# A change to a kernel

A Trainium2 kernel in raw Bass. Each change is traced through the code before it is run; then its result is given, and at the end why.

## The inputs

From the reference program:

~~~python
kernel_name = 'mk_adaln_d1_jaxref_r8_e971c3'
~~~

The reference program's inputs, by name, type and shape:

~~~text
L0_attn_x: float32 [1, 2048, 256]
L0_attn_w_qa: float32 [256, 96]
L0_attn_q_a_norm_w: float32 [96]
L0_attn_w_qb: float32 [96, 3072]
L0_attn_w_kva: float32 [256, 128]
L0_attn_kv_a_norm_w: float32 [64]
L0_attn_w_kvb: float32 [64, 4096]
L0_attn_w_o: float32 [2048, 256]
L0_ffn_w_gate: float32 [256, 8]
L0_ffn_wi_0: float32 [8, 256, 128]
L0_ffn_wi_1: float32 [8, 256, 128]
L0_ffn_wo: float32 [8, 128, 256]
L0_c: float32 [1, 256]
L0_wmod: float32 [256, 1536]
~~~

## The kernel

This version passes the check below. Parts that the changes do not touch are left out, as marked.

~~~python
import math
from contextlib import ExitStack
import numpy as np
import concourse.bass as bass
import concourse.mybir as mybir
F32 = mybir.dt.float32
F32R = mybir.dt.float32r
BF16 = mybir.dt.bfloat16
F16 = mybir.dt.float16
U32 = mybir.dt.uint32
ACT = mybir.ActivationFunctionType
ALU = mybir.AluOpType
AXX = mybir.AxisListType.X
P = 128
S, D = 2048, 256
H, QL, KVL = 16, 96, 64
DN, DR, DV = 128, 64, 128
E, M = 8, 128
NT = S // P
NP = H // 2
KD = D // P
BT = 4
NB = NT // BT
BW = BT * P
SCALE = 1.0 / math.sqrt(DN + DR)
# ... lines 26 to 32 stand in the diff
for _k, (_i, _h) in enumerate(ITEMS):
    FIRST.append(len(CHUNKS))
    for _c in range(_i // 4 + 1):
# ... lines 36 to 74 stand in the diff
    def sb(scope, name, shape, dt=F32):
        return scope.enter_context(nc.sbuf_tensor(name, shape, dt))
    def sem(name):
        return stack.enter_context(nc.semaphore(name))
    with stack:
# ... lines 80 to 86 stand in the diff
        neg_half = sb(stack, "neg_half", [P, 2 * BT])
        turnstile = sb(stack, "turnstile", [P, 1])
        attn = ExitStack()
        kt_a_hi = sb(attn, "kt_a_hi", [P, S], F32R)
        kt_a_lo = sb(attn, "kt_a_lo", [P, S], F32R)
        kt_b_hi = sb(attn, "kt_b_hi", [P, S], F32R)
        kt_b_lo = sb(attn, "kt_b_lo", [P, S], F32R)
        ql_hi = sb(attn, "ql_hi", [QL, S], F32R)
        ql_lo = sb(attn, "ql_lo", [QL, S], F32R)
        values = sb(attn, "values", [P, NT, 2 * KVL], F16)
        cos2 = sb(attn, "cos2", [P, S])
        sin2 = sb(attn, "sin2", [P, S])
        ident16 = sb(attn, "ident16", [P, P], BF16)
        mask16 = sb(attn, "mask16", [P, P], BF16)
        wq_dram = nc.dram_tensor("wq_parts", (2, NP + 1, QL, 3 * P), F32, kind="Internal").ap()
# ... lines 102 to 105 left out
def prepare(nc, sb, sem, k):
    bank, lat, ident, modc, gates, neg_half = k["bank"], k["lat"], k["ident"], k["modc"], k["gates"], k["neg_half"]
    turnstile = k["turnstile"]
    w_vo, wq_dram, values, ident16, mask16 = k["w_vo"], k["wq_dram"], k["values"], k["ident16"], k["mask16"]
    kt = [(k["kt_a_hi"], k["kt_a_lo"]), (k["kt_b_hi"], k["kt_b_lo"]), (k["ql_hi"], k["ql_lo"])]
    with ExitStack() as own:
        flat = lat[:, :, :].rearrange("p t n -> p (t n)")
        ends = np.cumsum([0, H * (DN + DR), H * (DN + DV), H * D, KD * 6 * D, NT * DR, NT * DR]).tolist()
        wqb, wkvb, wov, wm, ck, sk = (flat[:, a:b] for a, b in zip(ends[:-1], ends[1:]))
        wqb = wqb[0:QL].rearrange("p (h n) -> p h n", h=H)
        wkvb = wkvb[0:KVL].rearrange("p (h n) -> p h n", h=H)
        wov = wov.rearrange("p (h n) -> p h n", h=H)
        wm = wm.rearrange("p (k n) -> p k n", k=KD)
        ck = ck.rearrange("p (t n) -> p t n", t=NT)
        sk = sk.rearrange("p (t n) -> p t n", t=NT)
        xs = sb(own, "xs", [P, NT, D])
        wa = sb(own, "wa", [P, KD, QL + KVL + DR])
        qnw = sb(own, "qnw", [QL, 1])
        kvnw = sb(own, "kvnw", [KVL, 1])
        wqb_t = sb(own, "wqb_t", [P, H, QL])
        wk_t = sb(own, "wk_t", [P, H, KVL])
        wv_t = sb(own, "wv_t", [P, H, KVL])
# ... lines 128 to 135 left out
        junk = sb(own, "junk", [P, BT, QL + KVL])
# ... lines 137 to 144 left out
        n_kk = BT * (2 * KVL + DR)
        kk = gate_place[:, 0:n_kk].rearrange("p (t n) -> p t n", t=BT)
        krot = gate_place[:, n_kk:n_kk + BT * DR].rearrange("p (t n) -> p t n", t=BT)
# ... lines 148 to 157 left out
        def group_out(kind, g):
# ... lines 159 to 161 left out
            to = wk_t if kind == "k" else wv_t
            return to[:, 8 * g:8 * g + 8, :], bank[n][:, :].rearrange("p (h n) -> p h n", h=8)
        even, odd = (wqb.rearrange("p (g two) n -> p g two n", two=2)[:, :, :, DN:].rearrange(
            "p g two (i e) -> p g two i e", e=2)[:, :, :, :, e] for e in range(2))
        def pair_cols(w, at, e):
            return w[:, :, at:at + DR].rearrange("p g (i e) -> p g i e", e=2)[:, :, :, e]
        moves = []
        for at, hd in ((KVL, 0), (P, 1)):
            moves += [(at, 0, even[:, :, hd], 1.0), (at, 1, odd[:, :, hd], 1.0)]
        for at, hd in ((2 * P, 1), (2 * P + DR, 0)):
            moves += [(at, 0, odd[:, :, hd], -1.0), (at, 1, even[:, :, hd], 1.0)]
        def abs_view(w, g, hd):
            at = 0 if hd == 0 else P + DR
            return w[:, 4 * g:4 * g + 4, at:at + KVL], bank[g][0:QL, :].rearrange(
                "p (j two n) -> p j two n", two=2, n=KVL)[:, :, hd, :]
        with nc.Block() as block:
            @block.sync
            def _(sp):
                for kd in range(KD):
                    sp.dma_start(ccol[:, kd:kd + 1], k["c"][0, kd * P:kd * P + P].rearrange("(p a) -> p a", a=1)).then_inc(ld_mod, 16)
                sp.dma_start(wm, k["wmod"].rearrange("(k p) n -> p k n", p=P)).then_inc(ld_mod, 16)
                sp.dma_start(qnw[:, :], k["q_norm"].rearrange("(p a) -> p a", a=1)).then_inc(ld_qb, 16)
                sp.dma_start(wqb, k["w_qb"].rearrange("p (h n) -> p h n", h=H)).then_inc(ld_qb, 16)
                sp.dma_start(wa[:, :, 0:QL], k["w_qa"].rearrange("(k p) n -> p k n", p=P)).then_inc(ld_a, 16)
                sp.dma_start(wa[:, :, QL:], k["w_kva"].rearrange("(k p) n -> p k n", p=P)).then_inc(ld_a, 16)
                sp.dma_start(wov, k["w_o"].rearrange("(h p) n -> p h n", p=P)).then_inc(ld_o, 16)
                sp.wait_ge(wqh_ok, 4 + len(moves))
                sp.wait_ge(wql_ok, 4 + len(moves))
# ... lines 190 to 263 left out
            def _(dve):
# ... lines 265 to 310 left out
                with dve.Fori(0, NB) as b:
# ... lines 312 to 327 left out
                    for t in range(BT):
# ... lines 329 to 337 left out
                        to = krot[:, t, :].rearrange("p (i e) -> p i e", e=2)
                        for e in range(2):
                            dve.tensor_tensor(out=to[:, :, e], in0=swapped[:, :, 1 - e], in1=skt[:, :, e],
                                              op=ALU.mult).then_inc(kk_v, 1)
                    for n, (hi, lo) in enumerate(kt):
                        dve.wait_ge(hi_ok, b * 3 + n + 1)
                        rows = QL if n == 2 else P
                        at = bass.ds(b * BW, BW)
                        dve.tensor_tensor(out=lo[:, at], in0=bank[(6, 7, 0)[n]][0:rows, :], in1=hi[:, at].bitcast(F32),
                                          op=ALU.subtract).then_inc(lo_ok, 1)
            @block.tensor
            def _(pe):
                pe.wait_ge(ld_mod, 16 * (KD + 1))
                pe.wait_ge(silu_c, 1)
                for j, part in enumerate((0, 1, 3, 4)):
                    for kd in range(KD):
                        at = part * D + kd * P
                        for kk_ in range(KD):
                            last = pe.matmul(bank[0][:, j * KD + kd:j * KD + kd + 1], wm[:, kk_, at:at + P],
                                             csilu[:, kk_:kk_ + 1], start=(kk_ == 0), stop=(kk_ == KD - 1))
                last.then_inc(mod_mm, 1)
                pe.wait_ge(crep_ok, KD)
                for j, part in enumerate((2, 5)):
                    for kk_ in range(KD):
                        last = pe.matmul(bank[1][:, j * D:j * D + D], crep[:, kk_, :], wm[:, kk_, part * D:part * D + D],
                                         start=(kk_ == 0), stop=(kk_ == KD - 1))
                last.then_inc(mod_mm, 1)
# ... lines 365 to 368 left out
                for kind, g in groups:
                    n, step, rows, of = {"q": (g, 4, QL, wqb), "k": (4 + g, 8, KVL, wkvb), "v": (6 + g, 8, KVL, wkvb)}[kind]
                    at = DN if kind == "v" else 0
                    for j in range(step):
                        last = pe.transpose(bank[n][:, j * (BW // step):j * (BW // step) + rows],
                                            of[:, step * g + j, at:at + P], ident[0:rows, 0:rows])
                    last.then_inc(wt_mm, 1)
                pe.wait_ge(wt_a, 4)
                pe.wait_ge(wt_v, 4)
                for g in range(2):
                    for j in range(8):
                        last = pe.matmul(bank[g][0:QL, j * KVL:j * KVL + KVL], wqb_t[:, 8 * g + j, :], wk_t[:, 8 * g + j, :],
                                         start=True, stop=True)
                    last.then_inc(abs_mm, 1)
                pe.wait_ge(ld_o, 16)
                for n in range(NP // 2):
                    for j in range(4):
                        h = 4 * n + j
                        last = pe.matmul(bank[2 + n][(h % 2) * KVL:(h % 2) * KVL + KVL, (j // 2) * D:(j // 2) * D + D],
                                         wv_t[:, h, :], wov[:, h, :], start=True, stop=True)
                    last.then_inc(vo_mm, 1)
                pe.wait_ge(wql_ok, 4 + len(moves))
                pe.wait_ge(vo_ok, NP // 2)
                pe.wait_ge(ld_a, 32)
                with pe.Fori(0, NB) as b:
                    pe.wait_ge(xn_ok, b * BT + BT)
                    for kd in range(KD):
                        for t in range(BT):
                            last = pe.transpose(bank[kd][:, t * P:t * P + P], xn[:, t, kd * P:kd * P + P], ident[:, :])
                        last.then_inc(xt_mm, 1)
                    pe.wait_ge(ht_ok, b * KD + KD)
                    for t in range(BT):
                        for kd in range(KD):
                            last = pe.matmul(bank[2 + t][:, 0:QL + KVL + DR], ht[:, kd, t * P:t * P + P], wa[:, kd, :],
                                             start=(kd == 0), stop=(kd == KD - 1))
                        last.then_inc(a_mm, 1)
                    pe.wait_ge(kk_ok, b + 1)
                    for n, at in enumerate((0, KVL)):
                        for t in range(BT):
                            last = pe.transpose(bank[6 + n][:, t * P:t * P + P], kk[:, t, at:at + P], ident[:, :])
                        last.then_inc(kk_mm, 1)
                    for t in range(BT):
                        last = pe.transpose(bank[0][0:QL, t * P:t * P + P], qn[:, t, :], ident[:, :])
                    last.then_inc(kk_mm, 1)
def attend(nc, sb, sem, k):
    bank, lat, rowsum, ident, wq_dram, values = k["bank"], k["lat"], k["rowsum"], k["ident"], k["wq_dram"], k["values"]
    cos2, sin2, ident16, mask16 = k["cos2"], k["sin2"], k["ident16"], k["mask16"]
    kt_hi, kt_lo = (k["kt_a_hi"], k["kt_b_hi"]), (k["kt_a_lo"], k["kt_b_lo"])
    ql = (k["ql_hi"], k["ql_lo"])
    s_bank, t_bank, o_bank = bank[0:S_RING], bank[S_RING:S_RING + 2], bank[S_RING + 2]
    with ExitStack() as own:
        wq = [sb(own, f"wq_pair_{p}", [QL, 3 * P], F32R) for p in ("hi", "lo")]
        q_hi = sb(own, "q_hi", [P, 2, 2, BW], F32R)
        q_lo = sb(own, "q_lo", [P, 2, 2, BW], F32R)
        qf = sb(own, "qf", [P, 2, BW])
        qs = sb(own, "qs", [P, BW])
        probs = sb(own, "probs", [P, P_RING, BW])
        pt = sb(own, "pt", [P, PT_RING, BW])
        pt_lo = sb(own, "pt_lo", [P, PT_RING, BW], F16)
        mx = sb(own, "mx", [P, MX_RING, 4])
        nmx = sb(own, "nmx", [P, MX_RING])
        shift = sb(own, "shift", [P, MX_RING])
        wq_in = sem("wq_in")
        q_sum = sem("q_sum")
        q_hi_ok = sem("q_hi_ok")
        q_lo_ok = sem("q_lo_ok")
        sc_done = sem("sc_done")
        chunk_max = sem("chunk_max")
        row_max = sem("row_max")
        max_ok = sem("max_ok")
        exp_done = sem("exp_done")
        use_done = sem("use_done")
        bank_read = {e: sem(f"bank_read_{e}") for e in "av"}
        low_ok = {e: sem(f"low_ok_{e}") for e in "vp"}
        pv_done = sem("pv_done")
# ... lines 444 to 488 stand in the diff
                sp.wait_ge(wq_in, 32 * (NP + 1))
# ... lines 490 to 569 stand in the diff
                                dve.wait_ge(use_done, hp * NU + (BASE_USES + u + 1))
                                dve.wait_ge(pv_done, hp * NC + (CREDIT + s - PT_RING + 1))
                                dve.tensor_copy(full, bank_of(u)[:, 0:n * P]).then_inc(bank_read["v"], 1)
                            if low_on_vector(s):
# ... lines 574 to 591 stand in the diff
                pe.sem_inc(pv_done, CREDIT)
# ... lines 593 to 620 stand in the diff
                    wait_read(pe, hp, u - 2)
                    for j in range(n):
                        last = pe.transpose(bank_of(u)[:, j * P:j * P + P], probs[:, s % P_RING, j * P:j * P + P], ident[:, :])
                    last.then_inc(use_done, 1)
                def weigh(hp, s):
                    item, c, n = CHUNKS[s]
                    e = "v" if low_on_vector(s) else "p"
                    pe.wait_ge(low_ok[e], hp * LOWS[e] + lows(e, s + 1))
                    if s == FIRST[item]:
                        pe.wait_ge(sum_read, hp * NI + (item + 1))
                    for j in range(n):
                        key = 4 * c + j
                        high = cut(pt[:, s % PT_RING, j * P:j * P + P])
                        end = s == FIRST[item + 1] - 1 and j == n - 1
                        pe.matmul(o_bank[:, 0:2 * KVL], high, values[:, key, :], start=(c == 0 and j == 0), stop=False)
# ... lines 636 to 664 stand in the diff
    bank, lat, rowsum, ident, gates = k["bank"], k["lat"], k["rowsum"], k["ident"], k["gates"]
    modc, neg_half, w_vo, turnstile = k["modc"], k["neg_half"], k["w_vo"], k["turnstile"]
    with ExitStack() as own:
        xs = sb(own, "xs_again", [P, NT, D])
        wi = [sb(own, f"wi_{n}", [P, KD, E, M]) for n in range(2)]
        wo = sb(own, "wo_sb", [P, E, D])
        wg = sb(own, "wg", [P, KD, E])
        den = sb(own, "den", [P, BT, H])
        rden = sb(own, "rden", [P, BT, H])
        lat_n = sb(own, "lat_n", [P, 2, H, KVL])
        lat_t = sb(own, "lat_t", [P, 2, NP, P])
        y = sb(own, "y", [P, BT, D])
        stats = sb(own, "stats2", [P, BT, 6])
# ... lines 678 to 680 left out
        ht = sb(own, "ht2", [P, KD, BW])
# ... lines 682 to 694 left out
        silu = sb(own, "silu", [P, 2, BW])
        inner = sb(own, "inner", [P, 2, BW])
# ... lines 697 to 700 left out
        with nc.Block() as block:
            @block.sync
            def _(sp):
                sp.dma_start(xs[:, :, :], k["x"].rearrange("a (t p) d -> p (a t) d", p=P)).then_inc(q["x2_in"], 16)
                sp.dma_start(wg[:, :, :], k["w_gate"].rearrange("(k p) e -> p k e", p=P)).then_inc(q["wg_in"], 16)
                sp.dma_start(wo[:, :, :], k["wo"].rearrange("e p d -> p e d")).then_inc(q["wo_in"], 16)
                for n, w in enumerate(("wi_0", "wi_1")):
                    for kd in range(KD):
                        sp.dma_start(wi[n][:, kd], k[w].rearrange("e (k p) m -> k p e m", p=P)[kd]).then_inc(q["wi_in"], 16)
                rows = k["out"].rearrange("a (t p) d -> p (a t) d", p=P)
                with sp.Fori(0, NB) as b:
                    sp.wait_ge(q["down_read"], b * (BT * E) + BT * E)
                    sp.dma_start(rows[:, bass.ds(b * BT, BT), :], y[:, :, :]).then_inc(q["out_ok"], 16)
                sp.wait_ge(q["out_ok"], 16 * NB)
            @block.gpsimd
            def _(pool):
# ... lines 717 to 720 left out
                for e in range(E):
                    pool.tensor_tensor(out=wo[:, e, :], in0=wo[:, e, :], in1=gates[:, 1, :], op=ALU.mult).then_inc(q["wo_ok"], 1)
                with pool.Fori(0, NB) as b:
# ... lines 724 to 726 left out
            def _(act):
                with act.Fori(0, NB) as b:
                    for t in range(BT):
                        for half in range(2):
# ... lines 731 to 733 left out
                            act.activation(lat_t[:, t % 2, 4 * half:4 * half + 4, :],
                                           bank[half][:, :].rearrange("p (j n) -> p j n", n=P), ACT.Copy).then_inc(q["latt_ok"], 1)
                    for kd in range(KD):
                        act.wait_ge(q["xt2_mm"], b * KD + (kd + 1))
                        act.activation(ht[:, kd, :], bank[4 + kd][:, :], ACT.Identity, scale=modc[:, 3, kd:kd + 1],
                                       bias=modc[:, 2, kd:kd + 1]).then_inc(q["ht2_ok"], 1)
                    act.wait_ge(q["gap_ok"], b + 1)
                    act.activation(ratio[:, :], gap[:, :], ACT.Exp).then_inc(q["ratio_ok"], 1)
                    for e in range(E):
                        act.wait_ge(q["up_mm"], b * E + (e + 1))
                        if e >= 2:
                            act.wait_ge(q["inner_ok"], b * E + (e - 1))
                        act.activation(silu[:, e % 2, :], bank[(0, 6)[e % 2]][:, :], ACT.Silu).then_inc(q["silu_ok"], 1)
            @block.vector
            def _(dve):
# ... lines 749 to 755 stand in the diff
                    dve.wait_ge(q["rden_ok"], b + 1)
                    for t in range(BT):
                        if t >= 2:
                            dve.wait_ge(q["latt_mm"], b * 8 + (2 * t - 2))
                        dve.tensor_tensor(out=lat_n[:, t % 2], in0=lat[:, bass.ds(b * BT + t, 1), :].rearrange(
                            "p a (h n) -> p (a h) n", h=H), in1=rden[:, t, :].unsqueeze(2).to_broadcast([P, H, KVL]),
                            op=ALU.mult).then_inc(q["latn_ok"], 1)
                    with_x = xs[:, bass.ds(b * BT, BT), :]
                    for t in range(BT):
                        dve.wait_ge(q["att_mm"], b * BT + (t + 1))
                        dve.tensor_tensor(out=y[:, t, :], in0=bank[2 + t % 2][:, 0:D], in1=with_x[:, t, :],
                                          op=ALU.add).then_inc(q["y_ok"], 1)
# ... lines 768 to 775 left out
                    dve.tensor_scalar(rstd[:, :], mv[:, :, 1], LN_EPS, None, ALU.add).then_inc(q["var2_ok"], 1)
                    dve.wait_ge(q["rstd2_ok"], b + 1)
                    for t in range(BT):
                        dve.tensor_scalar(xn[:, t, :], y[:, t, :], mv[:, t, 0:1], rstd[:, t:t + 1], ALU.subtract,
                                          ALU.mult).then_inc(q["xn2_ok"], 1)
# ... lines 781 to 787 left out
                    dve.tensor_tensor(out=gap[:, :], in0=top[:, :, 1], in1=top[:, :, 0], op=ALU.subtract).then_inc(q["gap_ok"], 1)
# ... lines 789 to 793 left out
                    dve.tensor_scalar(total[:, :], ratio[:, :], 1.0, None, ALU.add).then_inc(q["tot_ok"], 1)
# ... lines 795 to 797 left out
                    dve.tensor_tensor(out=second_w[:, :], in0=ratio[:, :], in1=first_w[:, :], op=ALU.mult).then_inc(q["w2_ok"], 1)
                    dve.wait_ge(q["topf_ok"], b + 1)
                    dve.wait_ge(q["w2_ok"], b + 1)
                    for t in range(BT):
                        for n, (to, w) in enumerate(((route, first_w), (route2, second_w))):
                            dve.tensor_scalar(to[:, t, :], placesf[:, :], top_f[:, t, n:n + 1], w[:, t:t + 1], ALU.is_equal,
                                              ALU.mult).then_inc(q["route_a"], 1)
                    dve.wait_ge(q["route_a"], b * (2 * BT) + 2 * BT)
                    dve.tensor_tensor(out=route[:, :, :], in0=route[:, :, :], in1=route2[:, :, :], op=ALU.add).then_inc(q["route_ok"], 1)
                    dve.wait_ge(q["route_ok"], b + 1)
                    for e in range(E):
                        dve.wait_ge(q["silu_ok"], b * E + (e + 1))
                        dve.tensor_tensor(out=inner[:, e % 2, :], in0=silu[:, e % 2, :], in1=bank[(1, 7)[e % 2]][:, :],
                                          op=ALU.mult).then_inc(q["inner_ok"], 1)
                        for t in range(BT):
                            dve.wait_ge(q["down_mm"], b * (BT * E) + (BT * e + t + 1))
                            dve.scalar_tensor_tensor(out=y[:, t, :], in0=bank[2 + t][:, 0:D], scalar=route[:, t, e:e + 1],
                                                     in1=y[:, t, :], op0=ALU.mult, op1=ALU.add).then_inc(q["down_read"], 1)
                    dve.wait_ge(q["out_ok"], b * 16 + 16)
            @block.tensor
            def _(pe):
# ... lines 819 to 821 left out
                with pe.Fori(0, NB) as b:
                    def flip(t):
                        pe.wait_ge(q["latn_ok"], b * BT + (t + 1))
                        flat = lat_n[:, t % 2].rearrange("p h n -> p (h n)")
                        for half in range(2):
                            if t >= 1:
                                pe.wait_ge(q["latt_ok"], b * 8 + (2 * t - 1 + half))
                            for j in range(4):
                                at = (4 * half + j) * P
                                last = pe.transpose(bank[half][:, j * P:j * P + P], flat[:, at:at + P], ident[:, :])
                            last.then_inc(q["latt_mm"], 1)
                    def project(t):
# ... lines 834 to 836 left out
                        for g in range(NP):
                            last = pe.matmul(bank[2 + t % 2][:, 0:D], lat_t[:, t % 2, g, :], w_vo[:, g, :], start=(g == 0),
                                             stop=(g == NP - 1))
                        last.then_inc(q["att_mm"], 1)
# ... lines 841 to 844 left out
                    for kd in range(KD):
                        for t in range(BT):
                            last = pe.transpose(bank[4 + kd][:, t * P:t * P + P], xn[:, t, kd * P:kd * P + P], ident[:, :])
                        last.then_inc(q["xt2_mm"], 1)
                    pe.wait_ge(q["ht2_ok"], b * KD + KD)
                    for t in range(BT):
                        for kd in range(KD):
                            last = pe.matmul(bank[3][:, t * E:t * E + E], ht[:, kd, t * P:t * P + P], wg[:, kd, :],
                                             start=(kd == 0), stop=(kd == KD - 1))
                    last.then_inc(q["lg_mm"], 1)
                    def up(e):
                        if e >= 2:
                            pe.wait_ge(q["inner_ok"], b * E + (e - 1))
                        for n in range(2):
                            for kd in range(KD):
                                last = pe.matmul(bank[((0, 6)[e % 2], (1, 7)[e % 2])[n]][:, :], wi[n][:, kd, e, :], ht[:, kd, :],
                                                 start=(kd == 0), stop=(kd == KD - 1))
                        last.then_inc(q["up_mm"], 1)
# ... lines 863 to 872 left out
                            pe.matmul(bank[2 + t][:, 0:D], inner[:, e % 2, t * P:t * P + P], wo[:, e, :], start=True,
                                      stop=True).then_inc(q["down_mm"], 1)
NAMES = ["L0_attn_x", "L0_attn_w_qa", "L0_attn_q_a_norm_w", "L0_attn_w_qb", "L0_attn_w_kva", "L0_attn_kv_a_norm_w",
         "L0_attn_w_kvb", "L0_attn_w_o", "L0_ffn_w_gate", "L0_ffn_wi_0", "L0_ffn_wi_1", "L0_ffn_wo", "L0_c", "L0_wmod"]
def rotary_tables():
    inv = (np.float32(1.0) / np.float32(10000.0) ** (np.arange(0, DR, 2, dtype=np.float32) / np.float32(DR))).astype(np.float32)
    freqs = np.outer(np.arange(S, dtype=np.float32), inv).astype(np.float32)
    emb = np.concatenate((freqs, freqs), -1)
    return np.cos(emb).astype(np.float32), np.sin(emb).astype(np.float32)
def kernel(**inputs):
    import concourse.bacc as bacc
    from concourse.bass_utils import run_bass_kernel_spmd
# ... lines 885 to 891 stand in the diff
    out = nc.dram_tensor("out_0", (1, S, D), F32, kind="ExternalOutput").ap()
    adaln_block_kernel(nc, *args, out)
    result = run_bass_kernel_spmd(nc, [arrays], core_ids=[0])
    return result.results[0]["out_0"]
~~~

## The check

Each version is built for the chip and then run in the instruction-level simulator with its race detector on. The run must end, and the outputs must be finite and agree with the reference within bounds. A version can fail by a data race, a semaphore race, a deadlock, NaN or inf, wrong values, a read of memory that it has not written, or a refusal by the build. The simulator fills memory that was never written with NaN and refuses most reads of bytes that still belong to an earlier tile.

## Change 1, to the kernel above

~~~diff
--- before.py
+++ after.py
@@ -26,7 +26,8 @@
 LN_EPS, RMS_EPS = 1e-5, 1e-6
 MASKED = -1.0e30
 P_SHIFT = 10 * math.log(2.0)
-ITEMS = [(i, h) for i in range(NT) for h in range(2)]
+NG = NT // BT
+ITEMS = [(g + NG * j, h) for g in range(NG) for j in (3, 0, 2, 1) for h in range(2)]
 NI = len(ITEMS)
 CHUNKS = []
 FIRST = []
@@ -36,39 +37,41 @@
         CHUNKS.append((_k, _c, min(4, _i + 1 - 4 * _c)))
 NC = len(CHUNKS)
 FIRST.append(NC)
-S_RING, P_RING, PT_RING, MX_RING = 5, 8, 5, 8
+S_RING, P_RING, PT_RING, MX_RING = 5, 5, 5, 8
 assert NC % S_RING == NC % P_RING == NC % PT_RING == NI % MX_RING == 0
 CREDIT = 32
-PREP_ROUND = {8 * c + 1: c for c in range(4)}
-PREP_READS = (2, 2, 1)
+AHEAD, BEHIND = S_RING - 1, 3
+STEPS = range(NC + BEHIND)
+PREP = {FIRST[2 * BT * c]: c for c in range(NG)}
+PART_STEPS = (0, 2, 4)
+ADD_STEPS = (6, 7)
+PREP_READS = ({"v": 1, "a": 1}, {"v": 1, "a": 1}, {"v": 1})
 def evac_on_vector(s):
     return s % 4 == 3
 def low_on_vector(s):
     return s % 4 == 1
-ROUNDS = range(NI + 2)
-def chunks_of(item):
-    return list(range(FIRST[item], FIRST[item + 1])) if 0 <= item < NI else []
+def prep_at(s, steps):
+    return [(c, n) for start, c in PREP.items() for n, after in enumerate(steps) if start + after == s]
 USES = []
-for _r in ROUNDS:
-    USES += [("t", s) for s in chunks_of(_r - 1)]
-    if _r in PREP_ROUND:
-        USES += [("q", PREP_ROUND[_r], part) for part in range(len(PREP_READS))]
+for _s in range(NC):
+    USES += [("q", c, part) for c, part in prep_at(_s, PART_STEPS)] + [("t", _s)]
 NU = len(USES)
 assert NU % 2 == 0
 USE = {u: n for n, u in enumerate(USES)}
-def reader(u):
+def readers(u):
     if u[0] == "q":
-        return "v", PREP_READS[u[2]]
-    return ("v" if evac_on_vector(u[1]) else "a"), 1
+        return PREP_READS[u[2]]
+    return {"v" if evac_on_vector(u[1]) else "a": 1}
 def reads(e, n):
-    return sum(steps for who, steps in map(reader, USES[:n]) if who == e)
+    return sum(readers(u).get(e, 0) for u in USES[:n])
 READS = {e: reads(e, NU) for e in "av"}
-BASE_READS = {"a": CREDIT, "v": CREDIT + sum(PREP_READS)}
+FIRST_READS = {e: sum(r.get(e, 0) for r in PREP_READS) for e in "av"}
+BASE_READS = {e: CREDIT + FIRST_READS[e] for e in "av"}
 BASE_USES = CREDIT + len(PREP_READS)
 def lows(e, n):
     return sum(low_on_vector(s) == (e == "v") for s in range(n))
 LOWS = {e: lows(e, NC) for e in "vp"}
-MANY = [s for s in range(NC) if len(chunks_of(CHUNKS[s][0])) > 1]
+MANY = [s for s in range(NC) if ITEMS[CHUNKS[s][0]][0] >= 4]
 def adaln_block_kernel(nc, x, w_qa, q_norm, w_qb, w_kva, kv_norm, w_kvb, w_o, w_gate, wi_0, wi_1, wo, c, wmod,
                        cos_t, sin_t, cos_k, sin_k, out):
     stack = ExitStack()
@@ -80,7 +83,7 @@
         bank = [stack.enter_context(nc.psum_tensor(f"bank{n}", [P, BW], F32)) for n in range(8)]
         lat = sb(stack, "lat", [P, NT, H * KVL])
         w_vo = sb(stack, "w_vo", [P, NP, D])
-        rowsum = sb(stack, "rowsum", [P, NT, H, 4])
+        rowsum = sb(stack, "rowsum", [P, NT, H + 2, 4])
         ident = sb(stack, "ident", [P, P])
         gates = sb(stack, "gates", [P, 2, D])
         modc = sb(stack, "modc", [P, 4, KD])
@@ -444,45 +447,47 @@
         sum_read = sem("sum_read")
         zeroed = sem("zeroed")
         def wait_read(eng, hp, n):
-            e, steps = reader(USES[n % NU])
-            before = reads(e, n % NU) - (READS[e] if n < 0 else 0)
-            eng.wait_ge(bank_read[e], hp * READS[e] + (BASE_READS[e] + before + steps))
+            for e, steps in readers(USES[n % NU]).items():
+                before = reads(e, n % NU) - (READS[e] if n < 0 else 0)
+                eng.wait_ge(bank_read[e], hp * READS[e] + (BASE_READS[e] + before + steps))
         def bank_of(use):
             return t_bank[use % 2]
-        def query_products(pe, c, part, use):
+        def by_group(a, g):
+            return a[:, :].rearrange("p (t g n) -> p g t n", g=NG, n=P)[:, g]
+        def query_products(pe, g, part, use):
             w = [wq[p][:, part * P:part * P + P] for p in range(2)]
-            x = [ql[p][:, c * BW:c * BW + BW] for p in range(2)]
+            x = [by_group(ql[p], g) for p in range(2)]
+            to = bank_of(use)[:, :].rearrange("p (t n) -> p t n", n=P)
             for n, (a, b) in enumerate(((0, 0), (0, 1), (1, 0))):
-                last = pe.matmul(bank_of(use)[:, :], w[a], x[b], start=(n == 0), stop=(n == 2))
+                last = pe.matmul(to, w[a], x[b], start=(n == 0), stop=(n == 2))
             last.then_inc(use_done, 1)
-        def query_rotation(dve, c, use, done, read):
-            at = slice(c * BW, c * BW + BW)
-            for part, rot, rest in ((0, slice(DR, P), slice(0, DR)), (1, slice(0, DR), slice(DR, P))):
-                dve.wait_ge(use_done, done + part + 1)
-                of = bank_of(use + part)
-                dve.tensor_tensor(out=qf[rot, part, :], in0=of[rot, :], in1=cos2[rot, at], op=ALU.mult).then_inc(bank_read["v"], 1)
-                dve.tensor_copy(qf[rest, part, :], of[rest, :]).then_inc(bank_read["v"], 1)
-            dve.wait_ge(use_done, done + 3)
-            dve.tensor_tensor(out=qs[:, :], in0=bank_of(use + 2)[:, :], in1=sin2[:, at], op=ALU.mult).then_inc(bank_read["v"], 1)
-            dve.wait_ge(bank_read["v"], read)
-            for hd, rot in ((0, slice(DR, P)), (1, slice(0, DR))):
-                dve.tensor_tensor(out=qf[rot, hd, :], in0=qf[rot, hd, :], in1=qs[rot, :], op=ALU.add).then_inc(q_sum, 1)
-        def query_high(act, c, n):
-            for hd in range(2):
-                act.wait_ge(q_sum, n * 2 + (hd + 1))
-                act.activation(q_hi[:, c % 2, hd, :], qf[:, hd, :], ACT.Copy).then_inc(q_hi_ok, 1)
-        def query_low(pool, c, n):
-            for hd in range(2):
-                pool.wait_ge(q_hi_ok, n * 2 + (hd + 1))
-                pool.tensor_tensor(out=q_lo[:, c % 2, hd, :], in0=qf[:, hd, :], in1=q_hi[:, c % 2, hd, :].bitcast(F32),
-                                   op=ALU.subtract).then_inc(q_lo_ok, 1)
+        ROT, PLAIN = (slice(DR, P), slice(0, DR)), (slice(0, DR), slice(DR, P))
+        def query_cosine(dve, g, part, use):
+            at = slice(g * BW, g * BW + BW)
+            if part < 2:
+                rot = ROT[part]
+                dve.tensor_tensor(out=qf[rot, part, :], in0=bank_of(use)[rot, :], in1=cos2[rot, at],
+                                  op=ALU.mult).then_inc(bank_read["v"], 1)
+            else:
+                dve.tensor_tensor(out=qs[:, :], in0=bank_of(use)[:, :], in1=sin2[:, at], op=ALU.mult).then_inc(bank_read["v"], 1)
+        def query_plain(act, part, use):
+            act.activation(qf[PLAIN[part], part, :], bank_of(use)[PLAIN[part], :], ACT.Copy).then_inc(bank_read["a"], 1)
+        def query_sum(dve, hd):
+            dve.tensor_tensor(out=qf[ROT[hd], hd, :], in0=qf[ROT[hd], hd, :], in1=qs[ROT[hd], :], op=ALU.add).then_inc(q_sum, 1)
+        def query_high(act, g, hd, n):
+            act.wait_ge(q_sum, n * 2 + (hd + 1))
+            act.activation(q_hi[:, g % 2, hd, :], qf[:, hd, :], ACT.Copy).then_inc(q_hi_ok, 1)
+        def query_low(pool, g, hd, n):
+            pool.wait_ge(q_hi_ok, n * 2 + (hd + 1))
+            pool.tensor_tensor(out=q_lo[:, g % 2, hd, :], in0=qf[:, hd, :], in1=q_hi[:, g % 2, hd, :].bitcast(F32),
+                               op=ALU.subtract).then_inc(q_lo_ok, 1)
         with nc.Block() as block:
             @block.sync
             def _(sp):
                 for part in range(2):
                     sp.dma_start(wq[part][:, :].bitcast(F32), wq_dram[part, 0]).then_inc(wq_in, 16)
                 with sp.Fori(0, NP) as hp:
-                    sp.wait_ge(use_done, hp * NU + (BASE_USES + USE["q", 2, 2] + 1))
+                    sp.wait_ge(use_done, hp * NU + (BASE_USES + USE["q", NG - 2, 2] + 1))
                     for part in range(2):
                         sp.dma_start(wq[part][:, :].bitcast(F32),
                                      wq_dram[part, bass.ds(hp + 1, 1)].rearrange("g p n -> (g p) n")).then_inc(wq_in, 16)
@@ -490,80 +495,104 @@
             @block.gpsimd
             def _(pool):
                 pool.memset(rowsum[:, :, :, :], 0.0).then_inc(zeroed, 1)
-                query_low(pool, 0, 0)
+                for hd in range(2):
+                    query_low(pool, 0, hd, 0)
                 with pool.Fori(0, NP) as hp:
-                    for r in ROUNDS:
-                        for s in chunks_of(r - 1):
-                            if not low_on_vector(s):
-                                wait_read(pool, hp, USE["t", s])
-                                full = pt[:, s % PT_RING, 0:CHUNKS[s][2] * P]
-                                pool.tensor_tensor(out=pt_lo[:, s % PT_RING, 0:CHUNKS[s][2] * P], in0=full, in1=cut(full),
-                                                   op=ALU.subtract).then_inc(low_ok["p"], 1)
-                        if r in PREP_ROUND:
-                            c = PREP_ROUND[r]
-                            query_low(pool, (c + 1) % 4, hp * 4 + (c + 1))
+                    for step in range(1, NC + 1):
+                        s = step - 1
+                        if not low_on_vector(s):
+                            wait_read(pool, hp, USE["t", s])
+                            full = pt[:, s % PT_RING, 0:CHUNKS[s][2] * P]
+                            pool.tensor_tensor(out=pt_lo[:, s % PT_RING, 0:CHUNKS[s][2] * P], in0=full, in1=cut(full),
+                                               op=ALU.subtract).then_inc(low_ok["p"], 1)
+                        for c, hd in prep_at(step - 2, ADD_STEPS):
+                            query_low(pool, (c + 1) % NG, hd, hp * NG + (c + 1))
             @block.scalar
             def _(act):
                 act.sem_inc(exp_done, CREDIT)
                 act.sem_inc(bank_read["a"], CREDIT)
                 act.wait_ge(zeroed, 1)
-                query_high(act, 0, 0)
-                def exponentials(hp, s):
-                    item, c, n = CHUNKS[s]
+                for part in range(2):
+                    act.wait_ge(use_done, CREDIT + part + 1)
+                    query_plain(act, part, part - 3)
+                for hd in range(2):
+                    query_high(act, 0, hd, 0)
+                def exponentials(turn, s):
+                    item, c, n = CHUNKS[s % NC]
                     i, h = ITEMS[item]
-                    act.wait_ge(max_ok, hp * NI + (item + 1))
-                    u = USE["t", (s - P_RING) % NC] - (NU if s < P_RING else 0)
-                    act.wait_ge(use_done, hp * NU + (BASE_USES + u + 1))
+                    ahead = s // NC
+                    act.wait_ge(max_ok, turn * NI + (ahead * NI + item + 1))
+                    u = USE["t", (s - P_RING) % NC] + ((s - P_RING) // NC) * NU
+                    act.wait_ge(use_done, turn * NU + (BASE_USES + u + 1))
                     act.activation(probs[:, s % P_RING, 0:n * P], s_bank[s % S_RING][:, 0:n * P], ACT.Exp,
                                    bias=shift[:, item % MX_RING:item % MX_RING + 1],
-                                   accum_out=rowsum[:, i, bass.ds(hp * 2 + h, 1), c]).then_inc(exp_done, 1)
+                                   accum_out=rowsum[:, i, bass.ds(turn * 2 + (2 * ahead + h), 1), c]).then_inc(exp_done, 1)
                 def evacuate(hp, s):
                     u, n = USE["t", s], CHUNKS[s][2]
                     act.wait_ge(use_done, hp * NU + (BASE_USES + u + 1))
                     act.wait_ge(pv_done, hp * NC + (CREDIT + s - PT_RING + 1))
                     act.activation(pt[:, s % PT_RING, 0:n * P], bank_of(u)[:, 0:n * P], ACT.Copy).then_inc(bank_read["a"], 1)
+                with act.Fori(0, 1) as start:
+                    for s in range(BEHIND):
+                        exponentials(start, s)
                 with act.Fori(0, NP) as hp:
-                    for r in ROUNDS:
-                        moves = [s for s in chunks_of(r - 1) if not evac_on_vector(s)]
-                        for s in moves[:2]:
-                            evacuate(hp, s)
-                        moves = moves[2:]
-                        for s in chunks_of(r):
-                            exponentials(hp, s)
-                            if moves:
-                                evacuate(hp, moves.pop(0))
-                        for s in moves:
-                            evacuate(hp, s)
-                        if r in PREP_ROUND:
-                            c = PREP_ROUND[r]
-                            query_high(act, (c + 1) % 4, hp * 4 + (c + 1))
+                    for step in STEPS:
+                        if step >= BEHIND:
+                            exponentials(hp, step)
+                        if 1 <= step <= NC and not evac_on_vector(step - 1):
+                            evacuate(hp, step - 1)
+                        for c, part in prep_at(step - 1, PART_STEPS):
+                            if part < 2:
+                                use = USE["q", c, part]
+                                act.wait_ge(use_done, hp * NU + (BASE_USES + use + 1))
+                                act.wait_ge(q_lo_ok, hp * (2 * NG) + (2 * (c + 1)))
+                                query_plain(act, part, use)
+                        for c, hd in prep_at(step - 1, ADD_STEPS):
+                            query_high(act, (c + 1) % NG, hd, hp * NG + (c + 1))
             @block.vector
             def _(dve):
                 dve.sem_inc(bank_read["v"], CREDIT)
                 dve.sem_inc(sum_read, 1)
-                query_rotation(dve, 0, -3, CREDIT, BASE_READS["v"])
-                def maximum(hp, item):
-                    n_chunks, slot = len(chunks_of(item)), item % MX_RING
-                    for s in chunks_of(item):
-                        _, c, n = CHUNKS[s]
-                        of = s_bank[s % S_RING][:, 0:n * P]
-                        dve.wait_ge(sc_done, hp * NC + (s + 1))
-                        if n_chunks > 1:
-                            dve.tensor_reduce(out=mx[:, slot, c:c + 1], in_=of, axis=AXX, op=ALU.max).then_inc(chunk_max, 1)
-                        else:
-                            dve.tensor_reduce(out=nmx[:, slot:slot + 1], in_=of, axis=AXX, op=ALU.max,
-                                              negate=True).then_inc(row_max, 1)
+                for part in range(3):
+                    dve.wait_ge(use_done, CREDIT + part + 1)
+                    query_cosine(dve, 0, part, part - 3)
+                dve.wait_ge(bank_read["v"], BASE_READS["v"])
+                dve.wait_ge(bank_read["a"], BASE_READS["a"])
+                for hd in range(2):
+                    query_sum(dve, hd)
+                def maximum(turn, s):
+                    item, c, n = CHUNKS[s % NC]
+                    ahead, slot = s // NC, item % MX_RING
+                    n_chunks = FIRST[item + 1] - FIRST[item]
+                    of = s_bank[s % S_RING][:, 0:n * P]
+                    dve.wait_ge(sc_done, turn * NC + (s + 1))
                     if n_chunks > 1:
-                        dve.wait_ge(chunk_max, hp * len(MANY) + (MANY.index(FIRST[item + 1] - 1) + 1))
+                        dve.tensor_reduce(out=mx[:, slot, c:c + 1], in_=of, axis=AXX, op=ALU.max).then_inc(chunk_max, 1)
+                    else:
+                        dve.tensor_reduce(out=nmx[:, slot:slot + 1], in_=of, axis=AXX, op=ALU.max, negate=True).then_inc(row_max, 1)
+                    if c < n_chunks - 1:
+                        return
+                    if n_chunks > 1:
+                        dve.wait_ge(chunk_max, turn * len(MANY) + (ahead * len(MANY) + MANY.index(s % NC) + 1))
                         dve.tensor_reduce(out=nmx[:, slot:slot + 1], in_=mx[:, slot, 0:n_chunks], axis=AXX, op=ALU.max,
                                           negate=True).then_inc(row_max, 1)
-                    dve.wait_ge(row_max, hp * NI + (item + 1))
+                    dve.wait_ge(row_max, turn * NI + (ahead * NI + item + 1))
                     dve.tensor_scalar(shift[:, slot:slot + 1], nmx[:, slot:slot + 1], P_SHIFT, None, ALU.add).then_inc(max_ok, 1)
+                with dve.Fori(0, 1) as start:
+                    for s in range(AHEAD):
+                        maximum(start, s)
                 with dve.Fori(0, NP) as hp:
-                    for r in ROUNDS:
-                        if r < NI:
-                            maximum(hp, r)
-                        for s in chunks_of(r - 1):
+                    for step in STEPS:
+                        if step < NC:
+                            maximum(hp, step + AHEAD)
+                        if step >= BEHIND and step - BEHIND + 1 in FIRST:
+                            i, h = ITEMS[CHUNKS[step - BEHIND][0]]
+                            dve.wait_ge(pv_done, hp * NC + (CREDIT + step - BEHIND + 1))
+                            dve.tensor_reduce(out=lat[:, i, bass.ds(hp * (2 * KVL) + h * KVL, KVL)],
+                                              in_=o_bank[:, 0:2 * KVL].rearrange("p (a n) -> p n a", a=2), axis=AXX,
+                                              op=ALU.add).then_inc(sum_read, 1)
+                        if 1 <= step <= NC:
+                            s = step - 1
                             u, n = USE["t", s], CHUNKS[s][2]
                             full = pt[:, s % PT_RING, 0:n * P]
                             if evac_on_vector(s):
@@ -574,18 +603,15 @@
                                 wait_read(dve, hp, u)
                                 dve.tensor_tensor(out=pt_lo[:, s % PT_RING, 0:n * P], in0=full, in1=cut(full),
                                                   op=ALU.subtract).then_inc(low_ok["v"], 1)
-                        if r >= 2:
-                            i, h = ITEMS[r - 2]
-                            dve.wait_ge(pv_done, hp * NC + (CREDIT + FIRST[r - 1]))
-                            dve.tensor_reduce(out=lat[:, i, bass.ds(hp * (2 * KVL) + h * KVL, KVL)],
-                                              in_=o_bank[:, 0:2 * KVL].rearrange("p (a n) -> p n a", a=2), axis=AXX,
-                                              op=ALU.add).then_inc(sum_read, 1)
-                        if r in PREP_ROUND:
-                            c = PREP_ROUND[r]
-                            use = USE["q", c, 0]
-                            dve.wait_ge(q_lo_ok, hp * 8 + (2 * (c + 1)))
-                            read = hp * READS["v"] + (BASE_READS["v"] + reads("v", use + 3))
-                            query_rotation(dve, (c + 1) % 4, use, hp * NU + (BASE_USES + use), read)
+                        for c, part in prep_at(step - 1, PART_STEPS):
+                            use = USE["q", c, part]
+                            dve.wait_ge(q_lo_ok, hp * (2 * NG) + (2 * (c + 1)))
+                            dve.wait_ge(use_done, hp * NU + (BASE_USES + use + 1))
+                            query_cosine(dve, (c + 1) % NG, part, use)
+                        for c, hd in prep_at(step, ADD_STEPS):
+                            for part in (hd, 2):
+                                wait_read(dve, hp, USE["q", c, part])
+                            query_sum(dve, hd)
             @block.tensor
             def _(pe):
                 pe.sem_inc(use_done, CREDIT)
@@ -593,28 +619,30 @@
                 pe.wait_ge(wq_in, 32)
                 for part in range(3):
                     if part == 2:
-                        pe.wait_ge(bank_read["v"], CREDIT + PREP_READS[0])
+                        for e in "av":
+                            pe.wait_ge(bank_read[e], CREDIT + PREP_READS[0][e])
                     query_products(pe, 0, part, part - 3)
-                pe.wait_ge(bank_read["v"], BASE_READS["v"])
-                def scores(hp, item):
+                for e in "av":
+                    pe.wait_ge(bank_read[e], BASE_READS[e])
+                def scores(turn, s):
+                    item, c, n = CHUNKS[s % NC]
                     i, h = ITEMS[item]
-                    tok = (i % 4) * P
-                    q = [w[:, (i // 4) % 2, h, tok:tok + P] for w in (q_hi, q_lo)]
-                    if i % 4 == 0 and h == 0:
-                        pe.wait_ge(q_lo_ok, hp * 8 + (2 * (i // 4) + 2))
-                    for s in chunks_of(item):
-                        _, c, n = CHUNKS[s]
-                        to = s_bank[s % S_RING]
-                        cols = max(n * P, 2 * P)
-                        at = slice(c * BW, c * BW + cols)
-                        keys = [kt_hi[h][:, at], kt_lo[h][:, at]]
-                        last_chunk = s == FIRST[item + 1] - 1
-                        pe.wait_ge(exp_done, hp * NC + (CREDIT + s - S_RING + 1))
-                        for m, (a, b) in enumerate(((0, 0), (0, 1), (1, 0))):
-                            last = pe.matmul(to[:, 0:cols], q[a], keys[b], start=(m == 0), stop=(m == 2 and not last_chunk))
-                        if last_chunk:
-                            last = pe.matmul(to[:, (n - 1) * P:n * P], ident16[:, :], mask16[:, :], start=False, stop=True)
-                        last.then_inc(sc_done, 1)
+                    ahead, g = s // NC, i % NG
+                    tok = (i // NG) * P
+                    q = [w[:, g % 2, h, tok:tok + P] for w in (q_hi, q_lo)]
+                    if item % (2 * BT) == 0 and c == 0:
+                        pe.wait_ge(q_lo_ok, turn * (2 * NG) + (ahead * 2 * NG + 2 * g + 2))
+                    to = s_bank[s % S_RING]
+                    cols = max(n * P, 2 * P)
+                    at = slice(c * BW, c * BW + cols)
+                    keys = [kt_hi[h][:, at], kt_lo[h][:, at]]
+                    diagonal = s % NC == FIRST[item + 1] - 1
+                    pe.wait_ge(exp_done, turn * NC + (CREDIT + s - S_RING + 1))
+                    for m, (a, b) in enumerate(((0, 0), (0, 1), (1, 0))):
+                        last = pe.matmul(to[:, 0:cols], q[a], keys[b], start=(m == 0), stop=(m == 2 and not diagonal))
+                    if diagonal:
+                        last = pe.matmul(to[:, (n - 1) * P:n * P], ident16[:, :], mask16[:, :], start=False, stop=True)
+                    last.then_inc(sc_done, 1)
                 def transpose(hp, s):
                     u, n = USE["t", s], CHUNKS[s][2]
                     pe.wait_ge(exp_done, hp * NC + (CREDIT + s + 1))
@@ -636,29 +664,23 @@
                         last = pe.matmul(o_bank[:, 0:KVL], pt_lo[:, s % PT_RING, j * P:j * P + P], values[:, key, 0:KVL],
                                          start=False, stop=end)
                     last.then_inc(pv_done, 1)
+                with pe.Fori(0, 1) as start:
+                    for s in range(AHEAD):
+                        scores(start, s)
                 with pe.Fori(0, NP) as hp:
-                    for r in ROUNDS:
-                        if r < NI:
-                            scores(hp, r)
-                        new, old = chunks_of(r - 1), chunks_of(r - 2)
-                        for s in new[:2]:
-                            transpose(hp, s)
-                        for s in old[:2]:
-                            weigh(hp, s)
-                        new, old = new[2:], old[2:]
-                        while new or old:
-                            if new:
-                                transpose(hp, new.pop(0))
-                            if old:
-                                weigh(hp, old.pop(0))
-                        if r in PREP_ROUND:
-                            c = PREP_ROUND[r]
-                            if c == 3:
+                    for step in STEPS:
+                        if step < NC:
+                            scores(hp, step + AHEAD)
+                        if step >= BEHIND:
+                            weigh(hp, step - BEHIND)
+                        for c, part in prep_at(step, PART_STEPS):
+                            if c == NG - 1 and part == 0:
                                 pe.wait_ge(wq_in, hp * 32 + 64)
-                            for part in range(3):
-                                use = USE["q", c, part]
-                                wait_read(pe, hp, use - 2)
-                                query_products(pe, (c + 1) % 4, part, use)
+                            use = USE["q", c, part]
+                            wait_read(pe, hp, use - 2)
+                            query_products(pe, (c + 1) % NG, part, use)
+                        if step < NC:
+                            transpose(hp, step)
 def cut(a):
     return a.bitcast(BF16).rearrange("p (n e) -> p n e", e=2)[:, :, 1]
 def experts(nc, sb, sem, k):
@@ -749,7 +771,7 @@
                 dve.wait_ge(q["x2_in"], 16)
                 dve.wait_ge(q["place_f"], 1)
                 with dve.Fori(0, NB) as b:
-                    dve.tensor_reduce(out=den[:, :, :], in_=rowsum[:, bass.ds(b * BT, BT), :, :], axis=AXX,
+                    dve.tensor_reduce(out=den[:, :, :], in_=rowsum[:, bass.ds(b * BT, BT), 0:H, :], axis=AXX,
                                       op=ALU.add).then_inc(q["den_ok"], 1)
                     dve.wait_ge(q["den_ok"], b + 1)
                     dve.reciprocal(rden[:, :, :], den[:, :, :]).then_inc(q["rden_ok"], 1)
@@ -885,7 +907,8 @@
     nc = bacc.Bacc("TRN2", target_bir_lowering=False, num_devices=1)
     cos, sin = rotary_tables()
     signs = np.where(np.arange(DR) % 2 == 0, np.float32(-1), np.float32(1))
-    tables = {"rope_cos_by_feature": np.ascontiguousarray(cos.T), "rope_sin_by_feature": np.ascontiguousarray(sin.T),
+    grouped = [np.ascontiguousarray(t.reshape(BT, NG, P, DR).transpose(3, 1, 0, 2).reshape(DR, S)) for t in (cos, sin)]
+    tables = {"rope_cos_by_feature": grouped[0], "rope_sin_by_feature": grouped[1],
               "rope_cos_by_token": cos, "rope_sin_by_token": sin * signs}
     arrays = {f"in_{n}": np.ascontiguousarray(inputs[n]) for n in NAMES} | tables
     args = [nc.dram_tensor(n, a.shape, mybir.dt.from_np(a.dtype), kind="ExternalInput").ap() for n, a in arrays.items()]
~~~

### Trace

1. Hunks in order.
 - ITEMS regrouped, i = g + 4j with j in (3,0,2,1). P_RING goes 8→5.
 - PREP, PART_STEPS, ADD_STEPS, USES, readers, BASE_READS and MANY are redefined.
 - rowsum grows to H+2 slots.
 - wait_read loops over the readers. query_products uses strided ql. The rotation is split into query_cosine (vector), query_plain (scalar) and query_sum.
 - The sp wait moves to USE["q",2,2], spelled with NG-2.
 - The pool, scalar, vector and tensor streams become one step per chunk, the last three with `Fori(0, 1)` starts: AHEAD=4, BEHIND=3.
 - experts reads `rowsum[..., 0:H, :]`. The cos/sin feature tables are regrouped.

2. Constants. Per group the items have 4,4,1,1,3,3,2,2 chunks, 20 in all, so NC=80. 80 divides by 5, and NI=32 by 8. FIRST[0,8,16,24] = 0,20,40,60, so PREP={0:0,20:1,40:2,60:3}. USES holds 80+12=92 entries, even. The diagonal chunk has c=j and n=g+1, so key 4c+n-1=i. The asserts hold.

3. Do the tables match the query columns? `by_group` takes token tile i=4t+g. The tables reshape to (BT, NG, P, DR) and transpose to (DR, g, t, p). `at = g*BW` and `tok = (i // NG) * P` agree with both. Closed.

4. Space and bounds. rowsum adds 16*2*4*4=512 bytes; probs loses 3*2048. The highest pair index is 7*2+2+0=16 in 18 slots, and the memset covers all of it. The prepare total has left-out lines and the growth is small. Closed by `H + 2`.

5. Score ring. Scores s runs 0..3 in the start loop, then 4..83 per hp, 80 per turn. Exponentials run 0..2, then 3..82, also 80. scores(83) waits for exp_done of chunk 78, which is at step 78, before PE step 79 needs it. exp(k) needs max(k+3) at most, which is vector step k-1, fed by PE step k-1. No cycle. probs slot: exp(5) waits for use_done of transpose 0; exp(0) waits for 35-5+1=31, covered by the credit. Closed.

6. q_lo_ok. The prologue gives 2, and c=0 gives 4 at pool steps 8 and 9. scores(20) at PE step 16 waits for 0+2+2=4. scores(80) waits for 8+2=10, met after c=3. q_hi slot 1 is rewritten after q_sum, which follows use_done of products issued after the older scores; MATMULs complete in program order, per the Trainium skill's TensorE page. Closed.

7. PSUM sharing by two readers. For part 0 the vector engine reads partitions 64..127 and the scalar engine 0..63 of one bank. The Trainium skill's PSUM page says different quadrants of one bank may be accessed together. No collision between these two readers.

8. Does the order of counting in `reads(e, n)` match the order in which each engine increments? USES is built as `[("q", c, part) ...] + [("t", _s)]`, so at s=0: index 0 = q(0,0), 1 = t0, 2 = t1, 3 = q(0,1), 4 = t2. The tensor queue follows this: products at step 0, then `transpose(hp, 0)`.
 The vector queue evacuates only when s%4==3, and the q steps are 0, 2, 4 after 0, 20, 40, 60, all even. Its order therefore agrees.

9. The scalar queue at step 1 first runs `evacuate(hp, step - 1)`, that is t0 (0%4 is not 3, so it is the scalar engine's), with an increment of bank_read["a"]. Only then does it run `for c, part in prep_at(step - 1, PART_STEPS)` with `query_plain(act, 0, 0)`. So t0 is read before q(0,0), the reverse of USES.
 Values for hp=0: credit 32 plus two prologue query_plain gives 34. evacuate(0) makes 35, query_plain of q(0,0) makes 36.

10. Who relies on the count for q(0,0)? `transpose(hp, 1)` has u=2 and calls `wait_read(pe, hp, 0)`. For e="a" it waits for BASE_READS 34 + before 0 + 1 = 35. For e="v" it waits for 35+0+1=36. The 35 is met by evacuate(0), which reads bank_of(1). It says nothing about query_plain, which reads bank_of(0)[0:64]. transpose(1) writes bank_of(2), the same t_bank[0]; chunk 1 has n=4, so all 512 columns and all 128 partitions.

11. Does another wait order the two? The PE's waits up to there:
 - exp_done for chunk 1 comes from the start loop at hp=0. In the middle, at s=21, exp(21) opens scalar step 21, before evacuate(20) and query_plain.
 - scores(5) waits for exp_done of chunk 0.
 - the v wait proves query_cosine, which itself waits for q_lo_ok and use_done, neither from this query_plain.
 - no weigh occurs at step 1; at step 21, weigh(18) waits for low_ok of an older chunk and for sum_read of an older item.
 None follows query_plain. The scalar engine's read of partitions 0..63 and the tensor engine's write of the same bank are unordered.

12. Repeats. At s=2 (2%4==2, scalar evacuation) q(0,1) has the same swap: uses 3 and 4, and transpose(3) at u=5 waits for use 3, one short. It recurs at 20, 22, 40, 42, 60 and 62 in every hp. Part 2 at s=4 has only a vector reader and is fine. The PE wait for t0 by q(0,1), use-2=1, asks for a≥36, which is reached after both; that one is safe.

13. query_sum. It waits for the same short count for part 0, but vector step 6 comes first with low(5) only after query_sum's neighbours: at step 6 the order is max, then the low for s=5 with `wait_read(dve, hp, u)`, a count beyond both query_plain calls, then query_sum. So qf is complete there. Closed for this path.

14. Remaining places. lat reduce at step s+3 waits for pv_done s+1 and the next item waits for sum_read. `chunk_max` and `row_max` carry `ahead`. wq reload waits for q(2,2), and c=3 waits for wq_in 64. All close.

15. Weighing. No cycle and no bound problem was found. The increments of bank_read["a"] come from one queue in order, so the semaphore itself is not contested; the count simply names the wrong read. The unordered pair is met in the first trip, transpose(1) against query_plain of q(0,0), on the same PSUM bank and quadrants. The missing edge exists on every schedule, and overlap would also be a bank collision. The forecast is a reported data race, before any comparison of values.

Verdict before the run: it fails with a data race (chance of passing: 5 in 100).

### Result

The version failed with a data race.

~~~text
PsumBankConflict: PSUM bank conflict (core 0): PE WRITE(bank5) and the earlier Activation READ(bank5) both use PSUM bank 5, partitions 0-31, and nothing orders them: the earlier instruction is Activation instruction #87 and engine PE is only synchronized with Activation instructions through #86.
Prior Instruction I-1057 : ACT Activation wait:S[q_lo_ok]>=R[Activation_tmp_1054] out=[dt.float32@qf_set:[[1024, 64], [1, 512]]] in=[dt.float32@bank5_set:[[512, 64], [1, 512]], 0, 1, 0] func=ActivationFunctionType.Copy  update:S[bank_read_a]++1
Current Instruction I-3699 :  PE Matmult wait:S[bank_read_a]>=R[PE_tmp_3696] out=[dt.float32@bank5_set:[[512, 128], [1, 128]]] in=[dt.float32@ident_set:[[128, 128], [1, 128]], dt.float32@probs_set+512:[[2560, 128], [1, 128]]] start_tensor_calc=True stop_tensor_calc=True is_transpose=True tile_size=(128, 128) tile_position=(0, 0) 
~~~

## Trying a fix

Steps 9 to 12 found it. Activation #87, I-1057, reads 64 partitions of bank5 and is `query_plain`; #86 is `evacuate`, where PE's `bank_read_a` wait stops before I-3699 writes bank5. The scalar queue must increment in USES order, for both parts and every group.

~~~diff
--- before.py
+++ after.py
@@ -540,6 +540,4 @@
                         if step >= BEHIND:
                             exponentials(hp, step)
-                        if 1 <= step <= NC and not evac_on_vector(step - 1):
-                            evacuate(hp, step - 1)
                         for c, part in prep_at(step - 1, PART_STEPS):
                             if part < 2:
@@ -548,4 +546,6 @@
                                 act.wait_ge(q_lo_ok, hp * (2 * NG) + (2 * (c + 1)))
                                 query_plain(act, part, use)
+                        if 1 <= step <= NC and not evac_on_vector(step - 1):
+                            evacuate(hp, step - 1)
                         for c, hd in prep_at(step - 1, ADD_STEPS):
                             query_high(act, (c + 1) % NG, hd, hp * NG + (c + 1))
~~~

With `query_plain` first, count 35 means q(0,0) was read and 36 means t0 was read, so `transpose(1)` waits for the right reader; uses 3 and 4 follow alike. The moved `q_lo_ok` wait could stall `evacuate`, but it asks only for the previous group's lows, whose chain ends before this step's transpose. No count or space changes. The remaining risk is a later fault that the first one hid, perhaps in lines left out. Chance of passing: 84 in 100.

The patched version passed the check.

The run confirms that the swapped scalar order passes with every other line of the change kept; the patched version was not run on a chip. It does not single out either part or any group. The patch cures the fault: each count now names the read that `transpose` relies on. It adds no wait; `evacuate` only stands behind `query_plain` in eight steps of each `hp` trip. The printed code shows no other place to mend.

## Why change 1 failed

The rule is in the code. `wait_read` turns a use into a count of `bank_read["a"]` by the order of `USES`, so the scalar queue must increment in that order.

In the kernel before the change only the vector engine read query uses, after that round's evacuations, as its `USES` listed them.

A chip run could go wrong too. If the transpose writes before `query_plain` has read, the query product is already overwritten. If the two accesses overlap in time, the Trainium skill's PSUM page gives `PSUM_COLLISION` and wrong read data for a TensorE write at the same time as a ScalarE read of one bank and quadrant. Not run.

The trace in hindsight. The forecast before the run was right, by the right cause. Steps 8 to 10 decided it, and step 11 ruled out other edges. The failing run settles that `query_plain` and the transpose are unordered. Step 12's second swap, q(0,1) against `transpose(3)`, recounts correctly; the failing run stopped before showing it, and the patched version removes it as well. Step 13's closure holds, since the low for s=5 waits beyond both `query_plain` calls. The patched version's pass supports the closures of steps 5, 6 and 14 in the simulator. Step 1 words the sp wait loosely: it named `USE["q", 2, 2]` before the change too, and only that use's place in `USES` moved. Step 4 closed the space without counting the prepare total, whose lines are left out; the patched version was built with the same buffers, which supports that closure.

To carry over. When a semaphore target is computed from a list of uses and a change alters the list, the engines that read a use or the order within a queue, compare, per engine, the list order with the order in which that engine's queue issues the counted reads, especially where two kinds of read fall in one step.
